# A change to a kernel

A Trainium2 kernel in raw Bass. Each change is traced through the code before it is run; then its result is given, and at the end why.

## The inputs

From the reference program:

~~~python
kernel_name = 'mk_rec_standalone_d1_rec_r8_d56f49'
~~~

The reference program's inputs, by name, type and shape:

~~~text
r_feature_vals: float32 [1024, 39]
r_feature_ids: int32 [1024, 39]
L0_rec_emb: float32 [125000, 16]
L0_rec_bias_emb: float32 [125000, 1]
L0_rec_cin_W0: float32 [200, 1521]
L0_rec_cin_b0: float32 [200]
L0_rec_cin_W1: float32 [200, 3900]
L0_rec_cin_b1: float32 [200]
L0_rec_cin_W2: float32 [200, 3900]
L0_rec_cin_b2: float32 [200]
L0_rec_dnn_W0: float32 [400, 624]
L0_rec_dnn_b0: float32 [400]
L0_rec_dnn_W1: float32 [400, 400]
L0_rec_dnn_b1: float32 [400]
L0_rec_fc_W: float32 [1, 800]
L0_rec_fc_b: float32 [1]
~~~

## The kernel

This version passes the check below. Parts that the changes do not touch are left out, as marked.

~~~python
from contextlib import ExitStack
import concourse.bass as bass
from concourse import mybir
P = 128
BATCH = 1024
FIELDS = 39
DIM = 16
VOCAB = 125000
EMB_COLS = DIM + 1
OUTS = 200
HID = 100
DNN = 400
TILES = BATCH // P
CHUNKS = TILES * DIM
SHIFTS = FIELDS // 2 + 1
PAIRS = SHIFTS * FIELDS
K_LAYER = [PAIRS, HID * FIELDS, HID * FIELDS]
KT = [-(-(k + 1) // P) for k in K_LAYER]
COL0 = [2 * OUTS * sum(KT[:n]) for n in range(3)]
QUARTER = 32
H_QUARTER = HID // 4
Q_COLS = QUARTER * KT[1]
GROUP = 4
DENSE_K = [FIELDS * DIM, DNN]
ROWS = [[P] * k for k in KT] + [[min(P, k - t) for t in range(0, k, P)] for k in DENSE_K]
FIRST, SECOND = 3, 4
DKT = len(ROWS[FIRST]) + len(ROWS[SECOND])
EARLY = 4
# ... lines 29 to 31 left out
ALU = mybir.AluOpType
ACT = mybir.ActivationFunctionType
AX_X = mybir.AxisListType.X
H_MAIN = 96
M_MAIN = 31
M_ALL = 60
XT_COLS = 64
ONE = FIELDS
BLOCK_M = 8
LAST_T = KT[1] - 1
SPARE = 24
L0_ROWS = 3 * FIELDS
L0_SLOTS = KT[0] + 1
ORDER = [("P", 0), ("D", 0), ("D", 1), ("P", 1), ("D", 2), ("D", 3), ("P", 2), ("D", 4), ("D", 5), ("P", 3),
         ("D", 6), ("D", 7), ("P", 4), ("D", 8), ("D", 9), ("P", 5), ("D", 10), ("D", 11)]
LAST = CHUNKS - 1
PRING, DRING, BANKS = 3, 4, 3
def layer_of(kind, g):
    return g // 2 if kind == "P" else 1 + g // 6
def tiles_of(kind, g):
    if kind == "P":
        return range(GROUP * (g % 2), min(GROUP * (g % 2) + GROUP, KT[0] if g < 2 else KT[1]))
    return range(2 * GROUP + GROUP * (g % 6), min(3 * GROUP + GROUP * (g % 6), KT[1]))
def present(i):
    if not isinstance(i, int):
        return (0, 1, 2)
    return tuple(n for n in range(3) if 0 <= i + 1 - n <= LAST)
def step_order(i):
    order = [g for g in ORDER if layer_of(*g) in present(i)]
    if isinstance(i, int) and i == 0:
        order.sort(key=lambda g: layer_of(*g))
    return order
def p_num(i, k):
    if not isinstance(i, int):
        return i * 6 + k
    first = {-1: 0, 0: 2, CHUNKS - 1: 6 * (CHUNKS - 1) - 2, CHUNKS: 6 * CHUNKS - 6}
    return first.get(i, 6 * i) + k
def d_num(i, d):
    if not isinstance(i, int):
        return i * 12 + (d - 6)
    return d if i == 0 else 12 * i - 6 + d if i < CHUNKS else 12 * CHUNKS - 12 + d
def p_slot(i, k):
    return p_num(i, k) % PRING if isinstance(i, int) else k % PRING
def d_slot(i, d):
    return d_num(i, d) % DRING if isinstance(i, int) else (d + 2) % DRING
def d_bank(i, d):
    return d_num(i, d) % BANKS if isinstance(i, int) else d % BANKS
def some(n):
    return not isinstance(n, int) or n > 0
def rec_kernel(nc, x_store, vals, ids, table, w0_ab, w0_ba, w1, w2, d0, d0_b, d1, d1_b, fc_w, fc_b, out):
    with ExitStack() as ctx:
        def sb(name, shape, dt):
            return ctx.enter_context(nc.sbuf_tensor(name, shape, dt))
        def sem(name):
            return ctx.enter_context(nc.semaphore(name))
        W = sb("W", [P, 2 * OUTS * sum(KT)], F32R)
# ... lines 88 to 94 left out
        raw = sb("raw", [P, FIELDS * EMB_COLS], F32)
        xin = sb("xin", [P, DIM, XT_COLS], F32)
        xt = sb("xt", [P, DIM, 2, QUARTER], F32)
        val = sb("val", [P, TILES * FIELDS], F32)
        idi = sb("idi", [P, TILES * FIELDS], I32)
        idx = sb("idx", [P, FIELDS], I32)
        fbias = sb("fbias", [P, TILES * FIELDS], F32)
# ... lines 102 to 120 left out
        NK = len(ROWS[FIRST])
# ... lines 122 to 135 left out
        D_PIECES = [(0, 3, D0_AT), (3, NK, D0_AT + 3 * DNN), (NK, NK + 2, 0), (NK + 2, DKT, 3 * BLOCK_M * P)]
        def dense_raw(a, b, at):
            return even[:, at:at + (b - a) * DNN].rearrange("p (k o) -> p k o", o=DNN)
        dense_h = [prod_p[:, s, :] for s in range(2)]
        dense_spent = acc_lo[:].rearrange("p n o -> p (n o)")[:, 0:DNN]
        acc = [ctx.enter_context(nc.psum_tensor(f"acc{n}", [P, 512], F32)) for n in range(3)]
        hrep = [ctx.enter_context(nc.psum_tensor(f"hrep{n + 1}", [P, 4, P], F32)) for n in range(2)]
        prod_d = [ctx.enter_context(nc.psum_tensor(f"prod_d{n}", [P, GROUP * P], F32)) for n in range(BANKS)]
        def dram(name, shape):
            return nc.dram_tensor(name, shape, F32, kind="Internal").ap()
# ... lines 146 to 150 left out
        s_small = sem("small_loaded")
# ... lines 152 to 157 left out
        s_wlo = sem("weights_low")
        s_ident = sem("ident_set")
        s_ids_in = sem("ids_loaded")
        s_xt0 = sem("first_inputs_turned")
        s_x0 = sem("first_inputs_stored")
        s_pairs = sem("first_pairs_laid_out")
        s_pt = sem("first_pairs_turned")
        s_l0c = sem("first_layer0_inputs")
        s_ids = sem("ids_step")
        s_mark = sem("pool_waited")
        s_mark_sp = sem("sync_waited")
        s_idx = sem("idx_copied")
        s_gather = sem("rows_gathered")
        s_xin = sem("inputs_scaled")
        s_xt = sem("inputs_turned")
        s_xs = sem("inputs_stored")
# ... lines 174 to 210 left out
        def weights(layer):
            return W[:, COL0[layer]:COL0[layer] + KT[layer] * 2 * OUTS].rearrange(
                "p (k two o) -> p k two o", two=2, o=OUTS)
        def raw_weights(layer, a, b):
            if layer == 0:
                return raw0[0][:, a:b, :]
            if a >= ODD:
                return odd[layer][:, a - ODD:b - ODD, :]
            return weights(layer)[:, a:b, 1, :].bitcast(F32)
        ODD = KT[1] - 3
        BLOCK_SEM = [32, 32, 32, 64]
        PIECES = [[(0, KT[0])]] + 2 * [[(8, 16), (0, 8), (16, ODD), (ODD, KT[1])]]
        W_DONE = [1, 5, 9]
        LIN_DMAS = [2, 8, 8]
        W_DMAS = [7, 13, 13]
        W2_AT = {3: 0, 4: 1, 5: 2, 6: 3}
        W2_NEEDED = {("D", 6): 6, ("P", 4): 7, ("D", 8): 8, ("D", 11): 9}
        def pairs(c):
            return xrep[:, 1, :, :].rearrange("p t n -> p (t n)")[
                :, c * L0_SLOTS * L0_ROWS:(c + 1) * L0_SLOTS * L0_ROWS].rearrange("p (s r) -> p s r", r=L0_ROWS)
        def rows_of_weights(engine, layer, src):
            used = H_QUARTER * FIELDS
            full = used // QUARTER
            for q in range(4):
                rows = lin[layer][used * q:used * (q + 1), :]
                engine.dma_start(rows[0:full * QUARTER, :].rearrange("(t s) o -> s t o", s=QUARTER),
                                 src[QUARTER * q:QUARTER * (q + 1), 0:full, :]).then_inc(s_lin[layer], 16)
                engine.dma_start(rows[full * QUARTER:used, :],
                                 src[QUARTER * q:QUARTER * q + used - full * QUARTER, full, :]).then_inc(
                                     s_lin[layer], 16)
        def load_weights(engine, layer, src):
# ... lines 242 to 244 left out
            s = s_w[layer]
            engine.dma_start(to[0:H_MAIN, :, :], rows[0:H_MAIN, 0:ODD, :]).then_inc(s, 16)
            engine.dma_start(rest[0:H_MAIN, 0:2, :], rows[0:H_MAIN, ODD:LAST_T, :]).then_inc(s, 16)
            for e in range(3):
                engine.dma_start(to[H_MAIN:P, BLOCK_M * e:BLOCK_M * (e + 1), :],
                                 rows[QUARTER * e:QUARTER * (e + 1), M_MAIN:FIELDS, :]).then_inc(s, 16)
            for i in range(4):
                engine.dma_start(to[H_MAIN + i:P:4, SPARE:ODD, :],
                                 rows[H_MAIN + i, 0:QUARTER, :].rearrange("(j t) o -> j t o", t=4)).then_inc(s, 16)
            engine.dma_start(rest[H_MAIN:P - 4, 0, :],
                             rows[H_MAIN:HID, QUARTER:FIELDS, :].rearrange("i j o -> j i o")).then_inc(s, 16)
            bias = H_QUARTER * FIELDS
            engine.dma_start(rest[P - 4:P - 3, 0, :],
                             src[bias % QUARTER:bias % QUARTER + 1, bias // QUARTER, :]).then_inc(s, 16)
            engine.dma_start(rest[H_MAIN:P, 1, :], rows[64:H_MAIN, LAST_T, :]).then_inc(s, 16)
            engine.dma_start(rest[:, 2, :],
                             rows[0:64, LAST_T, :].unsqueeze(0).broadcast_to([2, 64, OUTS])).then_inc(s, 16)
        @block.sync
        def _(sp):
            def waited():
                sp.sem_inc(s_mark_sp, 1)
# ... lines 266 to 272 left out
            def store_rows(first, at, count, done):
                for q in range(4):
                    for j, n in ((0, QUARTER), (1, M_ALL - QUARTER)):
                        sp.dma_start(
                            xs[bass.ds(first + at, count), QUARTER * j:QUARTER * j + n,
                               QUARTER * q:QUARTER * (q + 1)].rearrange("d c b -> c d b"),
                            xt[QUARTER * q:QUARTER * q + n, at:at + count, j, :]).then_inc(done, 16)
            def store_inputs(tile):
                sp.wait_ge(s_xt, tile + 1)
                waited()
                store_rows(tile * DIM, 0, DIM, s_xs)
            def store_dense_inputs(tile):
                sp.wait_ge(s_xs, tile * 128 + 128)
                waited()
                sp.dma_start(dense_in[bass.ds(tile, 1), :, :].rearrange("k (d m) n -> (k d) m n", m=FIELDS),
                             xs[bass.ds(tile * DIM, DIM), 0:FIELDS, :]).then_inc(s_din, 16)
            def field_rows(c, at, count):
                return xs[bass.ds(c, 1), at:at + count, :].rearrange("c m n -> (c m n)")
# ... lines 291 to 320 left out
            def step(i, buf):
                if not isinstance(i, int) or i + 2 <= LAST:
                    sp.wait_ge(s_prod_p, p_num(i, 1) + 1)
                    waited()
                    load_layer0(i + 2)
                full = 2 in present(i)
                if full:
                    sp.wait_ge(s_prod_d, d_num(i, 7) + 1)
                    waited()
                load_block(i + 1, buf, 1)
                if full:
                    sp.wait_ge(s_prod_d, d_num(i, 9) + 1)
                    waited()
                load_block(i + 1, buf, 2)
                if full:
                    sp.wait_ge(s_prod_p, p_num(i, 5) + 1)
                    waited()
                load_block(i + 1, buf, 0)
                if full:
                    sp.wait_ge(s_prod_d, d_num(i, 11) + 1)
                    waited()
                load_block(i + 1, buf, 3)
# ... lines 343 to 371 left out
            def load_dense(tile):
                to = dx[tile].rearrange("p (t n) -> p t n", n=P)
                sp.dma_start(to[:, 0:whole, :],
                             dense_in[tile, 0:whole * P, :].rearrange("(t p) n -> p t n", p=P)).then_inc(s_dx[tile], 16)
                sp.dma_start(to[0:rest, whole, :], dense_in[tile, whole * P:DENSE_K[0], :]).then_inc(s_dx[tile], 16)
# ... lines 377 to 394 left out
        def _(pool):
            def waited():
                pool.sem_inc(s_mark, 1)
            def copy_idx(tile, nth):
                nc.gpsimd.tensor_copy(idx[:], idi[:, bass.ds(tile * FIELDS, FIELDS)]).then_inc(s_idx, 1)
                pool.wait_ge(s_idx, nth)
                waited()
            def gather(m):
                nc.gpsimd.indirect_dma_start(
                    out=raw[:, m * EMB_COLS:(m + 1) * EMB_COLS], out_offset=None, in_=table,
                    in_offset=bass.IndirectOffsetOnAxis(ap=idx[:, m:m + 1], axis=0)).then_inc(s_gather, 16)
            def scale(tile, reuse):
                pool.wait_ge(s_gather, tile * (16 * FIELDS) + 16 * FIELDS)
                waited()
                if reuse:
                    pool.wait_ge(s_xt, tile)
                    waited()
                rows = raw[:].rearrange("p (m d) -> p d m", d=EMB_COLS)
                v = val[:, bass.ds(tile * FIELDS, FIELDS)]
                more = M_ALL - FIELDS
                nc.gpsimd.tensor_tensor(xin[:, :, 0:FIELDS], rows[:, 0:DIM, :],
                                        v.unsqueeze(1).broadcast_to([P, DIM, FIELDS]), ALU.mult).then_inc(s_xin, 1)
                nc.gpsimd.tensor_tensor(xin[:, :, FIELDS:M_ALL], rows[:, 0:DIM, 0:more],
                                        v[:, 0:more].unsqueeze(1).broadcast_to([P, DIM, more]),
                                        ALU.mult).then_inc(s_xin, 1)
                nc.gpsimd.tensor_tensor(fbias[:, bass.ds(tile * FIELDS, FIELDS)], rows[:, DIM, :], v,
                                        ALU.mult).then_inc(s_xin, 1)
                pool.wait_ge(s_xin, 3 * tile + 3)
                waited()
            def product(i, par, k):
                n, layer, tiles = p_num(i, k), layer_of("P", k), tiles_of("P", k)
                if k == 0:
                    if isinstance(i, int) and i < 1:
                        pool.wait_ge(s_l0c, (i + 2) * 2)
                    else:
                        pool.wait_ge(s_l0x, i * 96)
                elif k == 2:
                    pool.wait_ge(s_hrep[0], (i + 1) * 2 - 1)
                    pool.wait_ge(s_xblk[0], (i + 1) * 32)
                elif k == 4:
                    pool.wait_ge(s_hrep[1], i * 2 - 1)
                if some(n - 2):
                    pool.wait_ge(s_lo_p, n - 2)
                a, count = tiles[0], len(tiles)
                to = prod_p[:, p_slot(i, k), 0:count * P].rearrange("p (t n) -> p t n", n=P)
                if layer == 0:
                    one, many = l0x[:, 0, :], l0x[:, 1 + a:1 + a + count, :]
                else:
                    one, many = hrep_s[layer - 1][:], xrep[:, (par + layer - 1) % 2, a:a + count, :]
                nc.gpsimd.tensor_tensor(to, one.unsqueeze(1).broadcast_to([P, count, P]), many,
                                        ALU.mult).then_inc(s_prod_p, 1)
            def low(i, k):
                n, slot, cols = p_num(i, k), p_slot(i, k), len(tiles_of("P", k)) * P
                pool.wait_ge(s_hi_p, n + 1)
                nc.gpsimd.tensor_tensor(xlo_p[:, slot, 0:cols], prod_p[:, slot, 0:cols],
                                        xhi_p[:, slot, 0:cols].bitcast(F32), ALU.subtract).then_inc(s_lo_p, 1)
            def p_groups(i):
                return [g for kind, g in step_order(i) if kind == "P"]
            def step(i, par, ahead, rows=()):
                mine = p_groups(i)
                for at, k in enumerate(mine):
                    for m in rows[at * len(rows) // len(mine):(at + 1) * len(rows) // len(mine)]:
                        gather(m)
                    if at + 1 < len(mine):
                        product(i, par, mine[at + 1])
                    elif ahead is not None:
                        product(i + 1, 1 - par, ahead)
                    low(i, k)
            FREE_AT = 8
            COUNTS = [2] * 5 + [3] * 9 + [2]
            BEFORE = sum(COUNTS[0:DIM - 1 - FREE_AT])
            def gathers(j):
                n = (j - FREE_AT - 1) % DIM
                if j != FREE_AT:
                    for m in range(sum(COUNTS[0:n]), sum(COUNTS[0:n + 1])):
                        gather(m)
            nc.gpsimd.memset(ident[:], 0.0).then_inc(s_ident, 1)
            pool.wait_ge(s_ident, 1)
            nc.gpsimd.affine_select(out=ident[:], in_=ident[:], compare_op=ALU.not_equal, fill=1.0, base=0,
                                    pattern=[[-1, P]], channel_multiplier=1).then_inc(s_ident, 1)
            pool.wait_ge(s_ids, 4)
            for m in range(FIELDS):
                gather(m)
            pool.wait_ge(s_ids, 8)
            pool.wait_ge(s_gather, 16 * FIELDS)
            copy_idx(1, 1)
            pool.wait_ge(s_xin, 3)
            gather(0)
            product(-1, 1, 0)
            step(-1, 1, 0)
            step(0, 0, 0, range(1, 10))
            step(1, 1, 0, range(10, BEFORE))
            with pool.Fori(0, TILES - 1) as k:
                for j in range(DIM):
                    gathers(j)
# ... lines 490 to 496 left out
            step(CHUNKS, 0, None)
            pool.wait_ge(s_lo_p, p_num(CHUNKS, 5) + 1)
            nc.gpsimd.memset(prod_p[:, 0:2, DNN:GROUP * P], 0.0).then_inc(s_dpad, 1)
            def dense_weights_low(n):
                a, b, at = D_PIECES[n]
                pool.wait_ge(s_dwhi, n + 1)
                nc.gpsimd.tensor_tensor(dense_w[:, a:b, 1, :], dense_raw(a, b, at),
                                        dense_w[:, a:b, 0, :].bitcast(F32), ALU.subtract).then_inc(s_dwlo, 1)
            dense_weights_low(0)
            dense_weights_low(1)
            for tile in range(TILES):
                if tile == 2:
                    dense_weights_low(2)
                    dense_weights_low(3)
                pool.wait_ge(s_dxhi, tile + 1)
                s = tile % 3
                nc.gpsimd.tensor_tensor(dx_lo[s], dx[tile], dx_hi[s].bitcast(F32), ALU.subtract).then_inc(s_dxlo, 1)
        @block.tensor
        def _(pe):
            def split_tile(bank, hi, lo, w, first, last):
                pe.matmul(bank[:, 0:2 * OUTS], hi, w, start=first, stop=last, skip_group_check=True)
                return pe.matmul(bank[:, 0:OUTS], lo, w[:, 0:OUTS], start=False, stop=last, skip_group_check=True)
            def multiply(i, kind, g):
                layer, tiles = layer_of(kind, g), tiles_of(kind, g)
                c = i + 1 - layer
                if kind == "P":
                    pe.wait_ge(s_lo_p, p_num(i, g) + 1)
                    slot, hi_ring, lo_ring, done = p_slot(i, g), xhi_p, xlo_p, s_mm_p
                else:
                    pe.wait_ge(s_lo_d, d_num(i, g) + 1)
                    slot, hi_ring, lo_ring, done = d_slot(i, g), xhi_d, xlo_d, s_mm_d
                first, last = (kind, g) in (("P", 0), ("D", 0), ("D", 6)), (kind, g) in (("P", 1), ("P", 3), ("D", 11))
                if first and some(c):
                    pe.wait_ge((s_hbuf[0], s_hbuf[1], s_dot[2])[layer], c)
                if first and layer < 2 and isinstance(i, int) and c == 0:
                    pe.wait_ge(s_wlo, W_DONE[layer])
                if layer == 2 and isinstance(i, int) and i == 1 and (kind, g) in W2_NEEDED:
                    pe.wait_ge(s_wlo, W2_NEEDED[(kind, g)])
                for n, t in enumerate(tiles):
                    w = W[:, COL0[layer] + t * 2 * OUTS:COL0[layer] + (t + 1) * 2 * OUTS]
                    hi, lo = hi_ring[:, slot, n * P:(n + 1) * P], lo_ring[:, slot, n * P:(n + 1) * P]
                    start, end = first and n == 0, last and t == tiles[-1]
                    if layer > 0 and t == LAST_T:
                        mm = pe.matmul(acc[layer][:, 0:2 * OUTS], hi, w, start=start, stop=end,
                                       skip_group_check=True)
                    else:
                        mm = split_tile(acc[layer], hi, lo, w, start, end)
                mm.then_inc(done, 1)
            def turn(l, c, i):
                pe.wait_ge(s_hbuf[l], c + 1)
                if not isinstance(c, int) or c > 0:
                    pe.wait_ge(s_prod_d, d_num(i, 5 + 6 * l) + 1)
                pe.transpose(hrep[l][:, 0, :], hbuf[l][:], ident[:]).then_inc(s_turn[l], 1)
            def step(i):
                layers = present(i)
                for kind, g in step_order(i):
                    multiply(i, kind, g)
                    if (kind, g) == ("P", 3) and 2 in layers and 0 in layers:
                        turn(0, i + 1, i)
                    if (kind, g) == ("D", 10) and 1 in layers:
                        turn(1, i, i)
                if layers == (0,) or layers == (0, 1):
                    turn(0, i + 1, i)
                if layers == (0, 1):
                    turn(1, i, i)
            def first_inputs(c, banks):
                pe.wait_ge(s_pairs, 2 * c + 2)
                for n in range(L0_SLOTS):
                    t = pe.transpose(banks[n // 4][0:L0_ROWS, n % 4 * P:(n % 4 + 1) * P], pairs(c)[:, n, :], ident[:])
                    if n % 4 == 3:
                        t.then_inc(s_pt, 1)
            pe.wait_ge(s_ident, 2)
            pe.wait_ge(s_pad, 1)
            first_inputs(0, (prod_d[0], prod_d[1]))
            first_inputs(1, (prod_d[2], acc[2]))
            step(-1)
            step(0)
            step(1)
            with pe.Fori(2, LAST - 1) as i:
                step(i)
# ... lines 577 to 591 left out
            def dense_turn(tile):
                pe.wait_ge(s_dh, tile + 1)
                if tile >= 2:
                    pe.wait_ge(s_dhlo, tile - 1)
                for t in range(4):
                    mm = pe.transpose(prod_d[tile % 2][:, t * P:(t + 1) * P],
                                      dense_h[tile % 2][:, t * P:(t + 1) * P], ident[:])
                mm.then_inc(s_dt, 1)
# ... lines 600 to 625 left out
        def _(act):
            def load_layer0_weights():
                act.wait_ge(s_lin[0], 16 * LIN_DMAS[0])
                act.wait_ge(s_pad, 1)
                for to, src in zip(raw0, (lin_ab, lin_ba)):
                    for j in range(3):
                        n = min(KT[0], SHIFTS - KT[0] * j)
                        act.dma_start(to[FIELDS * j:FIELDS * (j + 1), 0:n, :],
                                      src[KT[0] * FIELDS * j:KT[0] * FIELDS * j + n * FIELDS, :].rearrange(
                                          "(t a) o -> a t o", a=FIELDS)).then_inc(s_w[0], 16)
                act.dma_start(raw0[0][L0_ROWS:L0_ROWS + 1, 0, :], lin_ab[PAIRS:PAIRS + 1, :]).then_inc(s_w[0], 16)
            def split_weights(layer, n):
                a, b = PIECES[layer][n]
                if layer == 0:
                    act.wait_ge(s_wsum, 1)
                else:
                    act.wait_ge(s_w[layer], 16 * W_DMAS[layer])
                nc.scalar.activation(weights(layer)[:, a:b, 0, :], raw_weights(layer, a, b), ACT.Copy).then_inc(s_whi, 1)
            def high(i, kind, g):
                cols = len(tiles_of(kind, g)) * P
                if kind == "P":
                    n, slot = p_num(i, g), p_slot(i, g)
                    act.wait_ge(s_prod_p, n + 1)
                    if some(n - (PRING - 1)):
                        act.wait_ge(s_mm_p, n - (PRING - 1))
                    nc.scalar.activation(xhi_p[:, slot, 0:cols], prod_p[:, slot, 0:cols], ACT.Copy).then_inc(s_hi_p, 1)
                else:
                    n, slot = d_num(i, g), d_slot(i, g)
                    act.wait_ge(s_prod_d, n + 1)
                    if some(n - (DRING - 1)):
                        act.wait_ge(s_mm_d, n - (DRING - 1))
                    nc.scalar.activation(xhi_d[:, slot, 0:cols], prod_d[d_bank(i, g)][:, 0:cols],
                                         ACT.Copy).then_inc(s_hi_d, 1)
            def low_copy(layer, c, i):
                if layer == 2:
                    act.wait_ge(s_mm_d, d_num(i, 11) + 1)
                else:
                    act.wait_ge(s_mm_p, p_num(i, 1 + 2 * layer) + 1)
                if some(c):
                    act.wait_ge(s_acc[layer], c)
                nc.scalar.activation(acc_lo[:, layer, :], acc[layer][:, OUTS:2 * OUTS],
                                     ACT.Copy).then_inc(s_acclo[layer], 1)
            def take(l, c):
                act.wait_ge(s_dot[l], c + 1)
                if some(c):
                    act.wait_ge(s_turn[l], c)
                nc.scalar.activation(hbuf[l][:, 0:H_MAIN], acc[l][:, 0:H_MAIN], ACT.Relu)
                nc.scalar.activation(hbuf[l][:, H_MAIN:P].rearrange("p (j i) -> p j i", i=4),
                                     acc[l][:, H_MAIN:HID].unsqueeze(1).broadcast_to([P, 8, 4]),
                                     ACT.Relu).then_inc(s_hbuf[l], 1)
            def spread(l, c, i):
                act.wait_ge(s_turn[l], c + 1)
                if some(c):
                    act.wait_ge(s_prod_p, p_num(i, 3 + 2 * l) + 1)
                h = hrep[l][:, 0, :]
                nc.scalar.activation(hrep_s[l][0:H_MAIN, :], h[0:H_MAIN, :], ACT.Copy)
                nc.scalar.activation(hrep_s[l][H_MAIN:P, :], h[0:QUARTER, :], ACT.Copy).then_inc(s_hrep[l], 1)
                nc.scalar.activation(hrep[l][0:H_MAIN, 2:4, :],
                                     h[0:H_MAIN, :].unsqueeze(1).broadcast_to([H_MAIN, 2, P]), ACT.Copy)
                nc.scalar.activation(hrep[l][H_MAIN:P, 3, :], h[QUARTER:2 * QUARTER, :], ACT.Copy)
                nc.scalar.activation(hrep[l][H_MAIN:P, 2, :], h[2 * QUARTER:3 * QUARTER, :], ACT.Copy)
                nc.scalar.activation(hrep[l][0:P - 4, 1, :], h[0:P - 4, :], ACT.Copy).then_inc(s_hrep[l], 1)
            def step(i):
                layers = present(i)
                inner = not (isinstance(i, int) and i < 1)
                p_groups = [g for kind, g in step_order(i) if kind == "P"]
                if layers == (2,):
                    spread(1, i - 1, i - 1)
                    high(i, "P", p_groups[0])
                    low_copy(2, i - 2, i - 1)
                for kind, g in step_order(i):
                    if kind == "D":
                        high(i, kind, g)
                    elif g != p_groups[-1]:
                        high(i, kind, g + 1)
                    elif 1 in layers and 2 in present(i + 1) and present(i + 1) != (2,):
                        high(i + 1, kind, 0 if 0 in present(i + 1) else 2)
                    elif layers == (0,):
                        high(i + 1, kind, 0)
                    if isinstance(i, int) and i == 1 and kind == "D" and g in W2_AT:
                        split_weights(2, W2_AT[g])
                    if (kind, g) == ("D", 2) and 1 in layers and not (isinstance(i, int) and i < 2):
                        low_copy(2, i - 2, i - 1)
                    if (kind, g) == ("D", 3) and 1 in layers and inner:
                        spread(1, i - 1, i - 1)
                    if (kind, g) == ("D", 4) and 0 in layers:
                        low_copy(0, i + 1, i)
                    if (kind, g) == ("P", 3) and layers == (0, 1):
                        take(0, i + 1)
                        spread(0, i + 1, i)
                    if (kind, g) == ("D", 6) and 0 in layers:
                        take(0, i + 1)
                    if (kind, g) == ("D", 8) and 1 in layers:
                        low_copy(1, i, i)
                    if (kind, g) == ("D", 9) and 0 in layers:
                        spread(0, i + 1, i)
                    if (kind, g) == ("D", 10) and 1 in layers:
                        take(1, i)
                    if (kind, g) == ("D", 8) and layers == (2,):
                        dense_weights_high(0)
                    if (kind, g) == ("P", 5) and layers == (2,):
                        dense_weights_high(1)
                if layers == (0,):
                    low_copy(0, i + 1, i)
                    take(0, i + 1)
                    spread(0, i + 1, i)
                if layers == (0, 1):
                    low_copy(1, i, i)
                    take(1, i)
            def dense_weights_high(n):
                a, b, at = D_PIECES[n]
                act.wait_ge(s_draw[n // 2], 32)
                act.wait_ge(s_mm_p, p_num(LAST, 3) + 1)
                nc.scalar.activation(dense_w[:, a:b, 0, :], dense_raw(a, b, at), ACT.Copy).then_inc(s_dwhi, 1)
            def dense_high(tile):
                act.wait_ge(s_dx[tile], 32)
                if tile >= 3:
                    act.wait_ge(s_da, tile - 2)
                nc.scalar.activation(dx_hi[tile % 3], dx[tile], ACT.Copy).then_inc(s_dxhi, 1)
            act.dma_start(lin_ab.rearrange("(t p) o -> p t o", p=P), w0_ab).then_inc(s_lin[0], 16)
            act.dma_start(lin_ba.rearrange("(t p) o -> p t o", p=P), w0_ba).then_inc(s_lin[0], 16)
            load_layer0_weights()
            split_weights(0, 0)
            for n in range(len(PIECES[1])):
                split_weights(1, n)
            rows_of_weights(act, 2, w2)
            high(-1, "P", 0)
            step(-1)
            step(0)
            step(1)
            with act.Fori(2, LAST - 1) as i:
                step(i)
# ... lines 758 to 779 left out
        def _(dve):
            def table_rows(cols, to, nth):
# ... lines 782 to 785 left out
                dve.wait_ge(s_ids, nth + 1)
                nc.vector.tensor_scalar(n, f, 0.0, float(VOCAB), ALU.is_lt, ALU.mult).then_inc(s_ids, 1)
                dve.wait_ge(s_ids, nth + 2)
                nc.vector.tensor_tensor(f, f, n, ALU.add).then_inc(s_ids, 1)
# ... lines 790 to 803 left out
                nc.vector.memset(hrep[l][H_MAIN:P, 1, :], 1.0)
            nc.vector.memset(l0x[H_MAIN:P, :, :], 1.0)
            nc.vector.memset(xin[:, :, M_ALL:XT_COLS], 0.0).then_inc(s_pad, 1)
            def first_scale():
                dve.wait_ge(s_small, 16)
                dve.wait_ge(s_gather, 16 * FIELDS)
                rows = raw[:].rearrange("p (m d) -> p d m", d=EMB_COLS)
                v, more = val[:, 0:FIELDS], M_ALL - FIELDS
                nc.vector.tensor_tensor(xin[:, :, 0:FIELDS], rows[:, 0:DIM, :],
                                        v.unsqueeze(1).broadcast_to([P, DIM, FIELDS]), ALU.mult).then_inc(s_xin, 1)
                nc.vector.tensor_tensor(xin[:, :, FIELDS:M_ALL], rows[:, 0:DIM, 0:more],
                                        v[:, 0:more].unsqueeze(1).broadcast_to([P, DIM, more]),
                                        ALU.mult).then_inc(s_xin, 1)
                nc.vector.tensor_tensor(fbias[:, 0:FIELDS], rows[:, DIM, :], v, ALU.mult).then_inc(s_xin, 1)
            def turn(a, b, done):
                nc.vector.transpose(xt[:, a:b, :, :].rearrange("p d j s -> p (d j) s"),
                                    xin[:, a:b, :].rearrange("p d (j s) -> p (d j) s", s=QUARTER)).then_inc(done, 1)
            def turn_inputs(tile):
                dve.wait_ge(s_xin, tile * 3 + 3)
                dve.wait_ge(s_xs, tile * 128)
                turn(0, DIM, s_xt)
            def lay_out_pairs(c):
                to = pairs(c).rearrange("p s (j a) -> p s j a", a=FIELDS)
                x = xin[:, c, 0:M_ALL]
                nc.vector.tensor_copy(to[:, 0, :, :], x[:, 0:FIELDS].unsqueeze(1).broadcast_to(
                    [P, 3, FIELDS])).then_inc(s_pairs, 1)
                nc.vector.tensor_copy(to[:, 1:L0_SLOTS, :, :], bass.AP(
                    tensor=x.tensor, offset=x.offset,
                    ap=[x.ap[0], [1, KT[0]], [KT[0], 3], [1, FIELDS]])).then_inc(s_pairs, 1)
            def first_layer0(c, banks):
                if c > 0:
                    dve.wait_ge(s_prod_p, 2 * c)
                for n, bank in enumerate(banks):
                    dve.wait_ge(s_pt, 2 * c + n + 1)
                    nc.vector.tensor_copy(l0x[0:L0_ROWS, 4 * n:4 * n + 4, :].rearrange("p s n -> p (s n)"),
                                          bank[0:L0_ROWS, :]).then_inc(s_l0c, 1)
            def split_weights(layer, pieces):
                for n in pieces:
                    a, b = PIECES[layer][n]
                    done = W_DONE[layer] - len(PIECES[layer]) + n + 1
                    dve.wait_ge(s_whi, done)
                    src, hi, lo = raw_weights(layer, a, b), weights(layer)[:, a:b, 0, :], weights(layer)[:, a:b, 1, :]
                    if layer > 0 and a == ODD:
                        nc.vector.tensor_tensor(lo[64:P, 2, :], hi[64:P, 2, :].bitcast(F32),
                                                hi[64:P, 2, :].bitcast(F32), ALU.subtract)
                        nc.vector.tensor_tensor(lo[0:64, 2, :], src[0:64, 2, :], hi[0:64, 2, :].bitcast(F32),
                                                ALU.subtract)
                        src, hi, lo = src[:, 0:2, :], hi[:, 0:2, :], lo[:, 0:2, :]
                    nc.vector.tensor_tensor(lo, src, hi.bitcast(F32), ALU.subtract).then_inc(s_wlo, 1)
            def product(i, par, d):
                n, layer, tiles = d_num(i, d), layer_of("D", d), tiles_of("D", d)
                if d % 6 == 0:
                    dve.wait_ge(s_hrep[layer - 1], (i + 2 - layer) * 2)
                if d in (0, 2, 4):
                    dve.wait_ge(s_xblk[1 + d // 2], (i + 1) * BLOCK_SEM[1 + d // 2])
                if some(n - (BANKS - 1)):
                    dve.wait_ge(s_lo_d, n - (BANKS - 1))
                a, count = tiles[0], len(tiles)
                to = prod_d[d_bank(i, d)][:, 0:count * P].rearrange("p (t n) -> p t n", n=P)
                if d % 6 == 5:
                    h = hrep[layer - 1][:, 1:1 + count, :]
                else:
                    h = hrep[layer - 1][:, 3 - d % 6 // 2 if d % 6 < 4 else 0, :].unsqueeze(1).broadcast_to(
                        [P, count, P])
                nc.vector.tensor_tensor(to, h, xrep[:, (par + layer - 1) % 2, a:a + count, :],
                                        ALU.mult).then_inc(s_prod_d, 1)
            def low(i, d):
                n, slot, bank = d_num(i, d), d_slot(i, d), prod_d[d_bank(i, d)]
                count = len(tiles_of("D", d))
                dve.wait_ge(s_hi_d, n + 1)
                split = (count - 1 if d % 6 == 5 else count) * P
                op = nc.vector.tensor_tensor(xlo_d[:, slot, 0:split], bank[:, 0:split],
                                             xhi_d[:, slot, 0:split].bitcast(F32), ALU.subtract)
                if d % 6 == 5:
                    op = nc.vector.tensor_tensor(xhi_d[64:P, slot, split:split + P], bank[0:64, split:split + P],
                                                 xhi_d[0:64, slot, split:split + P].bitcast(F32), ALU.subtract)
                op.then_inc(s_lo_d, 1)
            def evacuate(layer, c):
                dve.wait_ge(s_acclo[layer], c + 1)
                nc.vector.tensor_tensor(acc[layer][:, 0:OUTS], acc[layer][:, 0:OUTS], acc_lo[:, layer, :],
                                        ALU.add).then_inc(s_acc[layer], 1)
                o, f, n = ((HID, 0, HID), (HID, HID, HID), (0, 2 * HID, OUTS))[layer]
                dve.wait_ge(s_acc[layer], c + 1)
                nc.vector.scalar_tensor_tensor(
                    out=spent[:, 0:n], in0=acc[layer][:, o:o + n], scalar=0.0, in1=fcw[:, f:f + n],
                    op0=ALU.max, op1=ALU.mult,
                    accum_out=part[:, bass.ds(c + layer * CHUNKS, 1)]).then_inc(s_dot[layer], 1)
            def d_groups(i):
                return [g for kind, g in step_order(i) if kind == "D"]
            def step(i, par, ahead):
                layers, mine = present(i), d_groups(i)
                for at, d in enumerate(mine):
                    if at + 2 < len(mine):
                        product(i, par, mine[at + 2])
                    elif at + 2 - len(mine) < len(ahead):
                        product(i + 1, 1 - par, ahead[at + 2 - len(mine)])
                    low(i, d)
                    if isinstance(i, int) and i == 1 and d in W2_AT:
                        split_weights(2, [W2_AT[d]])
                    if d == 3 and 1 in layers and not (isinstance(i, int) and i < 2):
                        evacuate(2, i - 2)
                    if d == 5 and 0 in layers:
                        evacuate(0, i + 1)
                    if d == 9 and 1 in layers:
                        evacuate(1, i)
                if layers == (0, 1):
                    evacuate(1, i)
            dve.wait_ge(s_w[0], 16 * W_DMAS[0])
            nc.vector.tensor_tensor(raw0[0], raw0[0], raw0[1], ALU.add).then_inc(s_wsum, 1)
            split_weights(0, [0])
            split_weights(1, range(len(PIECES[1])))
            first_scale()
            dve.wait_ge(s_xin, 2)
            lay_out_pairs(0)
            turn(0, EARLY, s_xt0)
            lay_out_pairs(1)
            first_layer0(0, (prod_d[0], prod_d[1]))
            turn(EARLY, DIM, s_xt)
            first_layer0(1, (prod_d[2], acc[2]))
            dve.wait_ge(s_fc, 32)
            evacuate(0, 0)
            product(0, 0, 0)
            product(0, 0, 1)
            step(0, 0, [])
            product(1, 1, 0)
            product(1, 1, 1)
            step(1, 1, [0, 1])
# ... lines 931 to 943 left out
            def dense_first_sum(tile):
                bank = acc[tile % 2][:, 0:DNN]
                dve.wait_ge(s_da, tile + 1)
                nc.vector.tensor_tensor(bank, bank, dense_bias[:, 0:DNN], ALU.add).then_inc(s_dasum, 1)
            def dense_hidden_low(tile):
                dve.wait_ge(s_dhhi, tile + 1)
                nc.vector.tensor_tensor(dh_lo[tile % 2], prod_d[tile % 2][:], dh_hi[tile % 2].bitcast(F32),
                                        ALU.subtract).then_inc(s_dhlo, 1)
# ... lines 952 to 975 left out
            T = TILES
# ... lines 977 to 985 left out
def kernel(**inputs):
# ... lines 987 to 990 left out
    def rows_to_tiles(rows, tiles):
        full = np.zeros((tiles * P, rows.shape[1]), np.float32)
        full[:rows.shape[0]] = rows
        return np.ascontiguousarray(full.reshape(tiles, P, -1).transpose(1, 0, 2))
    w0 = a["L0_rec_cin_W0"]
    field = np.arange(FIELDS)
    left = np.tile(field, SHIFTS)
# ... lines 998 to 1001 left out
    def quartered_rows(n):
        used = H_QUARTER * FIELDS
        full = np.zeros((4, Q_COLS, OUTS), np.float32)
        full[:, :used] = a[f"L0_rec_cin_W{n}"].T.reshape(4, used, OUTS)
        full[0, used] = a[f"L0_rec_cin_b{n}"]
        return np.ascontiguousarray(
            full.reshape(4, KT[n], QUARTER, OUTS).transpose(0, 2, 1, 3).reshape(P, KT[n], OUTS))
# ... lines 1009 to 1025 left out
    args = [nc.dram_tensor(n, v.shape, mybir.dt.from_np(v.dtype), kind="ExternalInput").ap()
            for n, v in arrays.items()]
    args.append(nc.dram_tensor("scores", (BATCH,), F32, kind="ExternalOutput").ap())
    x_store = nc.dram_tensor("x_store", (BATCH, DIM * FIELDS), F32, kind="Internal").ap()
# ... lines 1030 to 1033 left out
~~~

## The check

Each version is built for the chip and then run in the instruction-level simulator with its race detector on. The run must end, and the outputs must be finite and agree with the reference within bounds. A version can fail by a data race, a semaphore race, a deadlock, NaN or inf, wrong values, a read of memory that it has not written, or a refusal by the build. The simulator fills memory that was never written with NaN and refuses most reads of bytes that still belong to an earlier tile.

## Change 1, to the kernel above

~~~diff
--- before.py
+++ after.py
@@ -57,10 +57,7 @@
         return (0, 1, 2)
     return tuple(n for n in range(3) if 0 <= i + 1 - n <= LAST)
 def step_order(i):
-    order = [g for g in ORDER if layer_of(*g) in present(i)]
-    if isinstance(i, int) and i == 0:
-        order.sort(key=lambda g: layer_of(*g))
-    return order
+    return [g for g in ORDER if layer_of(*g) in present(i)]
 def p_num(i, k):
     if not isinstance(i, int):
         return i * 6 + k
@@ -158,6 +155,7 @@
         s_wlo = sem("weights_low")
         s_ident = sem("ident_set")
         s_ids_in = sem("ids_loaded")
+        s_xin0 = sem("first_inputs_scaled")
         s_xt0 = sem("first_inputs_turned")
         s_x0 = sem("first_inputs_stored")
         s_pairs = sem("first_pairs_laid_out")
@@ -219,12 +217,15 @@
             return weights(layer)[:, a:b, 1, :].bitcast(F32)
         ODD = KT[1] - 3
         BLOCK_SEM = [32, 32, 32, 64]
-        PIECES = [[(0, KT[0])]] + 2 * [[(8, 16), (0, 8), (16, ODD), (ODD, KT[1])]]
-        W_DONE = [1, 5, 9]
+        PIECES = [[(0, KT[0])]] + 2 * [[(8, 16), (0, 8), (16, 24), (24, ODD), (ODD, KT[1])]]
+        W_DONE = [1, 6, 11]
         LIN_DMAS = [2, 8, 8]
         W_DMAS = [7, 13, 13]
-        W2_AT = {3: 0, 4: 1, 5: 2, 6: 3}
-        W2_NEEDED = {("D", 6): 6, ("P", 4): 7, ("D", 8): 8, ("D", 11): 9}
+        PACE = 32
+        W2_AT = {4: 0, 5: 1, 6: 2, 7: 3, 8: 4}
+        W_NEEDED = [{("P", 0): 1},
+                    {("D", 0): 2, ("P", 2): 3, ("D", 2): 4, ("D", 4): 5, ("D", 5): 6},
+                    {("D", 6): 7, ("P", 4): 8, ("D", 8): 9, ("D", 10): 10, ("D", 11): 11}]
         def pairs(c):
             return xrep[:, 1, :, :].rearrange("p t n -> p (t n)")[
                 :, c * L0_SLOTS * L0_ROWS:(c + 1) * L0_SLOTS * L0_ROWS].rearrange("p (s r) -> p s r", r=L0_ROWS)
@@ -481,9 +482,25 @@
             pool.wait_ge(s_xin, 3)
             gather(0)
             product(-1, 1, 0)
-            step(-1, 1, 0)
-            step(0, 0, 0, range(1, 10))
-            step(1, 1, 0, range(10, BEFORE))
+            product(-1, 1, 1)
+            low(-1, 0)
+            low(-1, 1)
+            product(0, 0, 0)
+            product(0, 0, 1)
+            low(0, 0)
+            low(0, 1)
+            for m in range(1, 4):
+                gather(m)
+            product(0, 0, 2)
+            product(0, 0, 3)
+            low(0, 2)
+            for m in range(4, 7):
+                gather(m)
+            product(1, 1, 0)
+            low(0, 3)
+            for m in range(7, 9):
+                gather(m)
+            step(1, 1, 0, range(9, BEFORE))
             with pool.Fori(0, TILES - 1) as k:
                 for j in range(DIM):
                     gathers(j)
@@ -528,10 +545,8 @@
                 first, last = (kind, g) in (("P", 0), ("D", 0), ("D", 6)), (kind, g) in (("P", 1), ("P", 3), ("D", 11))
                 if first and some(c):
                     pe.wait_ge((s_hbuf[0], s_hbuf[1], s_dot[2])[layer], c)
-                if first and layer < 2 and isinstance(i, int) and c == 0:
-                    pe.wait_ge(s_wlo, W_DONE[layer])
-                if layer == 2 and isinstance(i, int) and i == 1 and (kind, g) in W2_NEEDED:
-                    pe.wait_ge(s_wlo, W2_NEEDED[(kind, g)])
+                if isinstance(i, int) and c == 0 and (kind, g) in W_NEEDED[layer]:
+                    pe.wait_ge(s_wlo, W_NEEDED[layer][(kind, g)])
                 for n, t in enumerate(tiles):
                     w = W[:, COL0[layer] + t * 2 * OUTS:COL0[layer] + (t + 1) * 2 * OUTS]
                     hi, lo = hi_ring[:, slot, n * P:(n + 1) * P], lo_ring[:, slot, n * P:(n + 1) * P]
@@ -553,12 +568,10 @@
                     multiply(i, kind, g)
                     if (kind, g) == ("P", 3) and 2 in layers and 0 in layers:
                         turn(0, i + 1, i)
+                    if (kind, g) == ("D", 1) and isinstance(i, int) and i == 1:
+                        turn(1, 0, 0)
                     if (kind, g) == ("D", 10) and 1 in layers:
                         turn(1, i, i)
-                if layers == (0,) or layers == (0, 1):
-                    turn(0, i + 1, i)
-                if layers == (0, 1):
-                    turn(1, i, i)
             def first_inputs(c, banks):
                 pe.wait_ge(s_pairs, 2 * c + 2)
                 for n in range(L0_SLOTS):
@@ -569,8 +582,20 @@
             pe.wait_ge(s_pad, 1)
             first_inputs(0, (prod_d[0], prod_d[1]))
             first_inputs(1, (prod_d[2], acc[2]))
-            step(-1)
-            step(0)
+            multiply(-1, "P", 0)
+            multiply(-1, "P", 1)
+            turn(0, 0, -1)
+            multiply(0, "P", 0)
+            multiply(0, "P", 1)
+            multiply(0, "D", 0)
+            multiply(0, "D", 1)
+            multiply(0, "P", 2)
+            multiply(0, "D", 2)
+            multiply(0, "D", 3)
+            turn(0, 1, 0)
+            multiply(0, "D", 4)
+            multiply(0, "D", 5)
+            multiply(0, "P", 3)
             step(1)
             with pe.Fori(2, LAST - 1) as i:
                 step(i)
@@ -687,7 +712,6 @@
                 nc.scalar.activation(hrep[l][0:P - 4, 1, :], h[0:P - 4, :], ACT.Copy).then_inc(s_hrep[l], 1)
             def step(i):
                 layers = present(i)
-                inner = not (isinstance(i, int) and i < 1)
                 p_groups = [g for kind, g in step_order(i) if kind == "P"]
                 if layers == (2,):
                     spread(1, i - 1, i - 1)
@@ -700,19 +724,18 @@
                         high(i, kind, g + 1)
                     elif 1 in layers and 2 in present(i + 1) and present(i + 1) != (2,):
                         high(i + 1, kind, 0 if 0 in present(i + 1) else 2)
-                    elif layers == (0,):
-                        high(i + 1, kind, 0)
                     if isinstance(i, int) and i == 1 and kind == "D" and g in W2_AT:
                         split_weights(2, W2_AT[g])
                     if (kind, g) == ("D", 2) and 1 in layers and not (isinstance(i, int) and i < 2):
                         low_copy(2, i - 2, i - 1)
-                    if (kind, g) == ("D", 3) and 1 in layers and inner:
+                    if (kind, g) == ("D", 0) and isinstance(i, int) and i == 1:
+                        low_copy(1, 0, 0)
+                    if (kind, g) == ("D", 1) and isinstance(i, int) and i == 1:
+                        take(1, 0)
+                    if (kind, g) == ("D", 3) and 1 in layers:
                         spread(1, i - 1, i - 1)
                     if (kind, g) == ("D", 4) and 0 in layers:
                         low_copy(0, i + 1, i)
-                    if (kind, g) == ("P", 3) and layers == (0, 1):
-                        take(0, i + 1)
-                        spread(0, i + 1, i)
                     if (kind, g) == ("D", 6) and 0 in layers:
                         take(0, i + 1)
                     if (kind, g) == ("D", 8) and 1 in layers:
@@ -725,13 +748,6 @@
                         dense_weights_high(0)
                     if (kind, g) == ("P", 5) and layers == (2,):
                         dense_weights_high(1)
-                if layers == (0,):
-                    low_copy(0, i + 1, i)
-                    take(0, i + 1)
-                    spread(0, i + 1, i)
-                if layers == (0, 1):
-                    low_copy(1, i, i)
-                    take(1, i)
             def dense_weights_high(n):
                 a, b, at = D_PIECES[n]
                 act.wait_ge(s_draw[n // 2], 32)
@@ -746,12 +762,32 @@
             act.dma_start(lin_ba.rearrange("(t p) o -> p t o", p=P), w0_ba).then_inc(s_lin[0], 16)
             load_layer0_weights()
             split_weights(0, 0)
-            for n in range(len(PIECES[1])):
-                split_weights(1, n)
+            act.wait_ge(s_gather, 16 * PACE)
             rows_of_weights(act, 2, w2)
             high(-1, "P", 0)
-            step(-1)
-            step(0)
+            high(-1, "P", 1)
+            high(0, "P", 0)
+            split_weights(1, 0)
+            split_weights(1, 1)
+            low_copy(0, 0, -1)
+            take(0, 0)
+            spread(0, 0, -1)
+            high(0, "P", 1)
+            split_weights(1, 2)
+            high(0, "D", 0)
+            split_weights(1, 3)
+            high(0, "D", 1)
+            split_weights(1, 4)
+            high(0, "P", 2)
+            low_copy(0, 1, 0)
+            high(0, "D", 2)
+            high(0, "D", 3)
+            take(0, 1)
+            high(0, "P", 3)
+            high(0, "D", 4)
+            high(0, "D", 5)
+            spread(0, 1, 0)
+            high(1, "P", 0)
             step(1)
             with act.Fori(2, LAST - 1) as i:
                 step(i)
@@ -804,17 +840,18 @@
                 nc.vector.memset(hrep[l][H_MAIN:P, 1, :], 1.0)
             nc.vector.memset(l0x[H_MAIN:P, :, :], 1.0)
             nc.vector.memset(xin[:, :, M_ALL:XT_COLS], 0.0).then_inc(s_pad, 1)
-            def first_scale():
-                dve.wait_ge(s_small, 16)
-                dve.wait_ge(s_gather, 16 * FIELDS)
+            def first_scale(a, b, done):
                 rows = raw[:].rearrange("p (m d) -> p d m", d=EMB_COLS)
                 v, more = val[:, 0:FIELDS], M_ALL - FIELDS
-                nc.vector.tensor_tensor(xin[:, :, 0:FIELDS], rows[:, 0:DIM, :],
-                                        v.unsqueeze(1).broadcast_to([P, DIM, FIELDS]), ALU.mult).then_inc(s_xin, 1)
-                nc.vector.tensor_tensor(xin[:, :, FIELDS:M_ALL], rows[:, 0:DIM, 0:more],
-                                        v[:, 0:more].unsqueeze(1).broadcast_to([P, DIM, more]),
+                nc.vector.tensor_tensor(xin[:, a:b, 0:FIELDS], rows[:, a:b, :],
+                                        v.unsqueeze(1).broadcast_to([P, b - a, FIELDS]), ALU.mult).then_inc(done, 1)
+                nc.vector.tensor_tensor(xin[:, a:b, FIELDS:M_ALL], rows[:, a:b, 0:more],
+                                        v[:, 0:more].unsqueeze(1).broadcast_to([P, b - a, more]),
+                                        ALU.mult).then_inc(done, 1)
+            def first_biases():
+                rows = raw[:].rearrange("p (m d) -> p d m", d=EMB_COLS)
+                nc.vector.tensor_tensor(fbias[:, 0:FIELDS], rows[:, DIM, :], val[:, 0:FIELDS],
                                         ALU.mult).then_inc(s_xin, 1)
-                nc.vector.tensor_tensor(fbias[:, 0:FIELDS], rows[:, DIM, :], v, ALU.mult).then_inc(s_xin, 1)
             def turn(a, b, done):
                 nc.vector.transpose(xt[:, a:b, :, :].rearrange("p d j s -> p (d j) s"),
                                     xin[:, a:b, :].rearrange("p d (j s) -> p (d j) s", s=QUARTER)).then_inc(done, 1)
@@ -904,27 +941,45 @@
                         evacuate(2, i - 2)
                     if d == 5 and 0 in layers:
                         evacuate(0, i + 1)
+                    if d == 0 and isinstance(i, int) and i == 1:
+                        evacuate(1, 0)
                     if d == 9 and 1 in layers:
                         evacuate(1, i)
-                if layers == (0, 1):
-                    evacuate(1, i)
             dve.wait_ge(s_w[0], 16 * W_DMAS[0])
             nc.vector.tensor_tensor(raw0[0], raw0[0], raw0[1], ALU.add).then_inc(s_wsum, 1)
             split_weights(0, [0])
-            split_weights(1, range(len(PIECES[1])))
-            first_scale()
-            dve.wait_ge(s_xin, 2)
+            dve.wait_ge(s_small, 16)
+            dve.wait_ge(s_gather, 16 * FIELDS)
+            first_scale(0, EARLY, s_xin0)
+            dve.wait_ge(s_xin0, 2)
             lay_out_pairs(0)
             turn(0, EARLY, s_xt0)
             lay_out_pairs(1)
             first_layer0(0, (prod_d[0], prod_d[1]))
+            first_scale(EARLY, DIM, s_xin)
+            first_biases()
+            dve.wait_ge(s_xin, 3)
             turn(EARLY, DIM, s_xt)
             first_layer0(1, (prod_d[2], acc[2]))
+            split_weights(1, [0, 1])
             dve.wait_ge(s_fc, 32)
             evacuate(0, 0)
+            split_weights(1, [2])
             product(0, 0, 0)
             product(0, 0, 1)
-            step(0, 0, [])
+            product(0, 0, 2)
+            low(0, 0)
+            split_weights(1, [3])
+            product(0, 0, 3)
+            low(0, 1)
+            split_weights(1, [4])
+            product(0, 0, 4)
+            low(0, 2)
+            evacuate(0, 1)
+            product(0, 0, 5)
+            low(0, 3)
+            low(0, 4)
+            low(0, 5)
             product(1, 1, 0)
             product(1, 1, 1)
             step(1, 1, [0, 1])
~~~

### Trace

1. Hunks in order.
- `step_order` loses the sort at i == 0.
- New semaphore `s_xin0`.
- `PIECES` of layers 1 and 2 become five; `W_DONE = [1, 6, 11]`; `PACE`, `W2_AT`, `W_NEEDED`: counts of `s_whi`, `s_wlo`.
- Pool: steps -1 and 0 unrolled, gathers regrouped: `prod_p`, `xlo_p`, `raw`, `s_prod_p`, `s_lo_p`.
- PE `multiply` waits on `s_wlo` per group; `turn(1, 0, 0)` moves into step 1; prologue unrolled: `acc`, `hrep`, `s_turn`.
- ACT `step` loses its prologue cases and gains `low_copy(1, 0, 0)`, `take(1, 0)` at i = 1; prologue unrolled, with `act.wait_ge(s_gather, 16 * PACE)`.
- DVE: `first_scale` split by `a:b`, `first_biases`, `evacuate(1, 0)` in step 1, prologue unrolled: `xin`, `fbias`, `prod_d`.

2. Numbers. KT = [7, 31, 31], ODD = 28. `p_num`: step -1 gives 0, 1; step 0 gives 2..5; step 1 gives 6..11. `d_num`: step 0 gives 0..5; step 1 gives 6 + d. D tiles: 8-11, 12-15, 16-19, 20-23, 24-27, 28-30; P2 has 0-3, P3 has 4-7.

3. Do the weight counts cover the tiles? `done = W_DONE[layer] - 5 + n + 1` gives 2..6 for layer 1 and 7..11 for layer 2. Pieces (8,16), (0,8), (16,24), (24,28), (28,31) map to D0:2, P2:3, D2:4, D4:5, D5:6, as `W_NEEDED` says; D1, D3, P3 follow a covering wait on PE. Layer 2 in step 1 (c = 1 + 1 - 2 = 0) has the same map at 7..11. ACT issues its splits in count order: 1, then 2..6, then `W2_AT` d = 4..8. PE D6 waits for 7, made by DVE after `low(1, 4)`; D11 waits for 11, made after `low(1, 8)`. Each is made before the DVE `low` that the same PE group needs.

4. `act.wait_ge(s_gather, 16 * PACE)` waits for 512. Pool issues 39 gathers on `s_gather` with no wait between them, each `.then_inc(s_gather, 16)`, total 624. Question: does 512 name a fixed set of DMAs? The Trainium skill, DMA: Bandwidth & Descriptors, states that each of the 16 engines posts its own +1 and that with several DMAs in flight on one semaphore a later DMA's early completions can fill a partial count. So 512 can be met by different increments. Every other wait on `s_gather` is a full total (`16 * FIELDS`, `tile * (16 * FIELDS) + 16 * FIELDS`), and `gather(0)` of the next tile comes only after `pool.wait_ge(s_gather, 16 * FIELDS)`. What follows on ACT, `rows_of_weights(act, 2, w2)`, reads `w2` and writes `lin[2]`, not `raw`, so no data rests on the wait. The wait itself is still ambiguous on every schedule, and no line orders gathers 33..39 after it. This matches a semaphore race.

5. `xin`, `raw`, `s_xin`. `first_scale(0, EARLY, s_xin0)` follows the waits on `s_small` and `s_gather` 624; `dve.wait_ge(s_xin0, 2)` precedes the reads of c = 0, 1 and `turn(0, EARLY)`. `first_scale(EARLY, DIM, s_xin)` adds 2, `first_biases` adds 1, total 3 as before. Pool's `pool.wait_ge(s_xin, 3)` comes after all reads of `raw`, and the `s_xin0` reads finished before DVE's own wait. `dve.wait_ge(s_xin, 3)` guards the second `turn`. Pool gathers 0, 1-3, 4-6, 7-8, `range(9, BEFORE)`: no field is lost.

6. P ring, slot n % 3. `product` n waits `s_lo_p >= n - 2`: n = 3 waits 1, n = 4 waits 2, n = 5 waits 3, n = 6 waits 4; `low` n = 0..3 precede in Pool's order. Each `low` waits `s_hi_p >= n + 1`, so the old slot's readers are done. ACT order of highs is n = 0, 1, 2, 3, 4, 5, 6, each with `s_mm_p >= n - 2`. `low(-1, 1)` needs `high(-1, "P", 1)`, second on ACT. `product(0, 0, 0)` waits `s_l0c >= 4`, made by `first_layer0(1)`, which waits `s_prod_p >= 2`; both step -1 products come first. No cycle here.

7. Deadlock walk through step 0. ACT `high(0, "P", 0)` needs only `s_l0c` 4; DVE reaches that before `split_weights(1, [0, 1])`, which waits for ACT's next two lines. `low_copy(0, 0, -1)` waits `s_mm_p >= 2`, then `evacuate(0, 0)`, `take`, `turn(0, 0, -1)`, `spread` give `s_hrep[0]` = 2. `high(0, "P", 1)` needs `s_mm_p >= 1`; PE's P0 needs `s_hbuf[0] >= 1`. DVE `split_weights(1, [2])` then products 0..2; `product` 3 waits `s_lo_d >= 1`. `high(0, "P", 2)` needs n = 4 and `s_mm_p >= 2`, met. `low_copy(0, 1, 0)` waits `s_mm_p >= 4`, met by PE P1. `high(0, "D", 2)`, `low(0, 2)`, `evacuate(0, 1)`, `product(0, 0, 5)` (`s_lo_d >= 3`) run; `high(0, "D", 3)` precedes `take(0, 1)`. PE `turn(0, 1, 0)` waits `s_hbuf[0] >= 2` and `s_prod_d >= 6`, both reachable. `high(0, "P", 3)` needs `s_mm_p >= 3`; `high(0, "D", 4)` `s_mm_d >= 1`. `spread(0, 1, 0)` waits `s_turn[0] >= 2`, `s_prod_p >= 6`. `high(1, "P", 0)` needs n = 6 (`s_l0x >= 96`, SP after `s_prod_p >= 4`) and `s_mm_p >= 4`. The printed chain closes.

8. PSUM hazards. `turn(0, 1, 0)` writes `hrep[0]` after `s_prod_d >= 6`, the last DVE read of that bank; `spread(0, 0)` finished before those products (`s_hrep[0] >= 2`). `acc[0]`: PE P0 of step 0 waits `s_hbuf[0] >= 1`; of step 1, `>= 2`. `acc[2]` is first written at D6 of step 1, long after `first_layer0(1)`.

9. Step 1, layer 1 of chunk 0. ACT: `high(1, "P", 1)` (`s_mm_p >= 5`), `high(1, "D", 0)`, `low_copy(1, 0, 0)` waits `s_mm_p >= 6`, i.e. `multiply(0, "P", 3)`, last of the group, needing `low(0, 3)` on Pool, available. DVE: `product(1, 1, 2)`, `low(1, 0)`, `evacuate(1, 0)`. PE D0 of step 1 is `first` with c = 1 and waits `s_hbuf[1] >= 1`, from `take(1, 0)`, after `high(1, "D", 1)` (n = 7, `s_mm_d >= 4`, met in step 0). `take` waits `s_dot[1] >= 1` from `evacuate(1, 0)`. So `acc[1]` is restarted only after its last read. `turn(1, 0, 0)` follows D1 and feeds `spread(1, 0, 0)` after D3; `high(1, "P", 2)` needs `s_mm_p >= 6`; `high(1, "D", 3)` needs `s_mm_d >= 6`. DVE `product(1, 1, 6)` waits `s_hrep[1] >= 2` after `low(1, 3)`. All resolve.

10. The SP prologue, `load_block` and `load_weights` are partly left out, so the link from the delayed `rows_of_weights(act, 2, w2)` to `s_w[2]` is not traced.

11. Weighing. Data order and counts close in steps 3 and 5 to 9. The one open point is step 4: a wait at 512 inside 39 unordered gathers, reached on every schedule early in the run. The forecast is a semaphore race there; if the check tolerates a pacing wait that guards no data, the version would pass.

Verdict before the run: it fails with a semaphore race (chance of passing: 35 in 100).

### Result

The version failed with a semaphore race.

~~~text
SemaphoreRace: Activation (I-4782) waits for semaphore $124 rows_gathered >= 512, which can be met by Pool (I-1869) (incremented it to 16), Pool (I-1872) (incremented it to 32), Pool (I-1875) (incremented it to 48), Pool (I-1878) (incremented it to 64), Pool (I-1881) (incremented it to 80), Pool (I-1884) (incremented it to 96), Pool (I-1887) (incremented it to 112), Pool (I-1890) (incremented it to 128), Pool (I-1893) (incremented it to 144), Pool (I-1896) (incremented it to 160), Pool (I-1899) (incremented it to 176), Pool (I-1902) (incremented it to 192), Pool (I-1905) (incremented it to 208), Pool (I-1908) (incremented it to 224), Pool (I-1911) (incremented it to 240), Pool (I-1914) (incremented it to 256), Pool (I-1917) (incremented it to 272), Pool (I-1920) (incremented it to 288), Pool (I-1923) (incremented it to 304), Pool (I-1926) (incremented it to 320), Pool (I-1929) (increment
~~~

## Trying a fix

Step 4 found it: the message's 512 is ACT's `act.wait_ge(s_gather, 16 * PACE)`, and the cut list of Pool increments names members of the 39 unordered gathers. `PACE = FIELDS` makes it 624, the full total; `gather(0)` is ordered after those increments.

~~~diff
--- before.py
+++ after.py
@@ -222,5 +222,5 @@
         LIN_DMAS = [2, 8, 8]
         W_DMAS = [7, 13, 13]
-        PACE = 32
+        PACE = FIELDS
         W2_AT = {4: 0, 5: 1, 6: 2, 7: 3, 8: 4}
         W_NEEDED = [{("P", 0): 1},
~~~

At 624 all 39 gathers must finish, so no choice among increments remains; Pool's own wait for 624 puts `gather(0)` after them, as for the DVE wait. The first gathers wait only on `s_ids`, so a cycle through ACT is unlikely. ACT still delays `rows_of_weights(act, 2, w2)`. The remaining risk is a fault the first message hid, likely in the left-out SP prologue or layer 2 loads under the new weight order. Chance of passing: 76 in 100.

The patched version passed the check.

The run confirms the wait at 624; the patched version was not run on a chip. The patch cures the ambiguity but adds more order than needed: ACT now waits for all 39 gathers, 112 increments more than 512, so `rows_of_weights(act, 2, w2)` is issued only after the last of them. "The first gathers wait only on `s_ids`" is false: `pool.wait_ge(s_ident, 1)` stands before them. That no cycle runs through ACT rests in part on left-out lines, those that load and compute the ids; the run bears it out. The forecast guessed at a fault in the left-out SP prologue; none showed.

## Why change 1 failed

An increment that a wait does not count is safe when it is ordered after the wait or after the increments that the wait counted. The Trainium skill, DMA: Bandwidth & Descriptors, gives the ground: the DMA engines post their increments separately. The wait at 512 leaves 112 of the 624 increments uncounted, and they are ordered neither after the wait nor after the ones that it counted. Before the change the printed waits for this batch stood at its full total, which leaves none of its increments uncounted.

By the printed code only the checker objects: `rows_of_weights(act, 2, w2)` reads `w2` and writes `lin[2]`, not `raw`, so an early release would shift timing only (not run on a chip).

The trace in hindsight. The forecast was right, and step 4 decided it. The result settles the doubt of step 11: on a semaphore that several DMAs in flight increment, the check refuses a wait whose uncounted increments are ordered neither way, even when it guards no data.

Step 1 is false in listing `PACE` among the counts of `s_whi` and `s_wlo`: it is a number of gathers, used on `s_gather`.

Step 8 is false in "`acc[2]` is first written at D6 of step 1": the transposes of `first_inputs(1, (prod_d[2], acc[2]))` write it first; D6 starts its first accumulation.

Step 7's "SP after `s_prod_p >= 4`" rested on the SP prologue, which is left out. Step 4's claim that the wait in `scale` is a full total rested on the left-out body of Pool's loop. The patched version keeps the reordered prologue of steps 3 and 5 to 9, changing only the value of `PACE`.

To carry over. When a change adds a wait on a semaphore that several DMAs in flight increment, check that every increment it does not count is ordered after the wait or after the increments that it counts. If not, wait for the full total, give the subset its own semaphore, or order the remaining DMAs in one of those two ways, even when the wait only paces later work.
